# A change to a kernel

A Trainium2 kernel in raw Bass. Each change is traced through the code before it is run; then its result is given, and at the end why.

## The inputs

From the reference program:

~~~python
kernel_name = 'mk_macaron_d4_jaxref_r8_278f67'
~~~

The reference program's inputs, by name, type and shape:

~~~text
L0_attn_x: float32 [1, 2048, 128]
L0_attn_Wq: float32 [128, 1024]
L0_attn_Wk: float32 [128, 256]
L0_attn_Wv: float32 [128, 256]
L0_attn_Wconv: float32 [1536, 4]
L0_attn_Wa: float32 [128, 16]
L0_attn_Walpha: float32 [128, 16]
L0_attn_Wb: float32 [128, 4]
L0_attn_A_log: float32 [16]
L0_attn_dt_bias: float32 [16]
L0_attn_norm_w: float32 [64]
L0_attn_Wo: float32 [1024, 128]
L0_ffn_router_w: float32 [8, 128]
L0_ffn_router_b: float32 [8]
L0_ffn_expert_w: float32 [8, 128, 128]
L0_ffn_expert_b: float32 [8, 128]
L1_attn_W_in: float32 [128, 384]
L1_attn_b_in: float32 [384]
L1_attn_W_out: float32 [128, 128]
L1_attn_b_out: float32 [128]
L1_ffn_rw1: float32 [128, 128]
L1_ffn_rb1: float32 [128]
L1_ffn_rw2: float32 [128, 8]
L1_ffn_rb2: float32 [8]
L1_ffn_we1: float32 [8, 128, 512]
L1_ffn_be1: float32 [8, 512]
L1_ffn_we2: float32 [8, 512, 128]
L1_ffn_be2: float32 [8, 128]
L2_attn_guidance_trajectories: float32 [64, 128]
L2_ffn_router_gate: float32 [8, 128]
L2_ffn_w_gate: float32 [8, 512, 128]
L2_ffn_router_up: float32 [8, 128]
L2_ffn_w_up: float32 [8, 512, 128]
L2_ffn_router_down: float32 [8, 512]
L2_ffn_w_down: float32 [8, 128, 512]
L3_attn_a: float32 [128]
L3_attn_b: float32 [128]
L3_attn_w_out: float32 [128, 128]
L3_attn_b_out: float32 [128]
L3_ffn_router_w: float32 [128, 16]
L3_ffn_wg_r: float32 [16, 128, 32]
L3_ffn_wu_r: float32 [16, 128, 32]
L3_ffn_wd_r: float32 [16, 32, 128]
L3_ffn_wg_s: float32 [2, 128, 64]
L3_ffn_wu_s: float32 [2, 128, 64]
L3_ffn_wd_s: float32 [2, 64, 128]
~~~

## The kernel

This version passes the check below. Parts that the changes do not touch are left out, as marked.

~~~python
import numpy as np
import concourse.bass as bass
from concourse import mybir
from contextlib import ExitStack
F32 = mybir.dt.float32
BF16 = mybir.dt.bfloat16
ACT = mybir.ActivationFunctionType
ALU = mybir.AluOpType
AX = mybir.AxisListType
P = 128
D = 128
T = 2048
TB = 512
NB = T // TB
TPB = TB // P
# ... lines 16 to 18 left out
ROUTERS = 2
EXPERTS = 8
SLOT_TILES = 2 * TPB + EXPERTS - 1
# ... lines 22 to 25 left out
        self.sem, self.start = sem, LEAD
    def at(self, n):
        return n + (self.start + 1)
class Later:
    def __init__(self, counter, by):
        self.counter, self.by, self.sem = counter, by, counter.sem
    def at(self, n):
        return self.counter.at(n + self.by)
# ... lines 34 to 46 left out
        self.bank = [psum[:, b * TB:(b + 1) * TB] for b in range(8)]
# ... lines 48 to 506 left out
        at = (i * TPB + j) * ROUTERS + r
        return bass.IndirectOffsetOnAxis(ap=self.d.row[:, n, at:at + 1], axis=0)
    def pool_scatter(self, pool, n, first=0, end=4 * TPB, when=None):
        k, step = self.k, 0
        pool.wait_ge(self.placed.sem, self.placed.at(n))
        pool.wait_ge(self.tokens_out.sem, self.tokens_out.at(n))
        for step in range(first, end):
# ... lines 514 to 528 left out
        self.tiles, self.last, self.base = (t(n, [P, W]) for n in ("tiles", "last", "base"))
# ... lines 530 to 545 left out
        self.tiles, self.last, self.base = (t(n, [P, E]) for n in ("tiles", "last", "base"))
# ... lines 547 to 553 left out
        self.k, self.gather, self.mix, self.turn, self.add, self.added, self.passed = k, gather, mix, turn, add, added, passed
# ... lines 555 to 588 left out
        self.norm = Norm(k, st, self.xn, variance_bank=banks[0], later=norm_later, early=(stage in ("A1", "L1", "L2")),
                         centre_bank=centre_bank, copied_later=copied_later)
# ... lines 591 to 603 left out
    def pe(self, pe, step, n=0):
# ... lines 605 to 635 left out
    def act(self, act, step, n=0):
# ... lines 637 to 665 left out
    def dve(self, dve, step, n=0):
# ... lines 667 to 678 left out
class Opening:
# ... lines 680 to 688 left out
    def clear_slots(self, sp):
        k = self.k
        for rows in k.slot_rows + k.linear_rows[0] + k.linear_rows[1]:
            sp.dma_start(rows.rearrange("(t p) d -> p t d", p=P),
                         k.probs[:, 0:SLOT_TILES * D].rearrange("p (t d) -> p t d", d=D)).then_inc(k.stored, 16)
# ... lines 694 to 699 left out
    def dve(self, dve):
        k, left = self.k, self.expert_b
        dve.wait_ge(self.weights_here, 16)
        for part in range(3):
            dve.tensor_copy(k.expert_b_parts[:, part, :], left)
            dve.drain()
            if part < 2:
                dve.tensor_tensor(self.bias_rest[:, :], left, k.expert_b_parts[:, part, :], ALU.subtract)
                dve.drain()
                left = self.bias_rest[:, :]
# ... lines 710 to 719 left out
        for step in range(steps):
# ... lines 721 to 723 left out
        for step in range(steps):
# ... lines 725 to 727 left out
        for step in range(steps):
# ... lines 729 to 752 left out
def top1_ffn(k, w, loads=(), begun=False, follows=None, opening=None):
    nc, E = k.nc, 8
    with ExitStack() as s:
# ... lines 756 to 759 left out
        norm = Norm(k, st, xn, variance_bank=5)
        route = Route(k, st, "route", E, 1, 1, "all", rows, bias=w["router_b"])
        spread, scale, used = (k.counter(x) for x in ("spread", "scaled", "expert_used"))
        y_ready, x_done = k.counter("y_ready"), k.counter("x_done")
        spread_to = [k.bank[2], k.bank[3], k.bank[6]]
        bank_y = [k.bank[4], k.bank[7]]
        EXPERTS = NB * E
        block = s.enter_context(nc.Block())
        k.loads += len(loads)
        ahead = follows(k, st, later=NB, banks=(5,)) if follows else None
# ... lines 770 to 778 left out
        def _(pe):
# ... lines 780 to 808 left out
            def expert(n, e):
# ... lines 810 to 816 left out
                if e == 0 and n > 1:
                    pe.wait_ge(x_done.sem, x_done.at(n - 2))
# ... lines 819 to 875 left out
        def _(dve):
# ... lines 877 to 904 left out
            def add_to_x(n):
                dve.wait_ge(y_ready.sem, y_ready.at(n))
                xb = k.x[:, bass.ts(n, TB)]
                dve.scalar_tensor_tensor(xb, bank_y[n % 2], 0.5, xb, ALU.mult, ALU.add).then_inc(x_done.sem, 1)
# ... lines 909 to 919 left out
def sorted_silu_ffn(k, w, loads=(), begun=None, follows=None, leave=False):
    nc, C = k.nc, 4
    TILES, RING, LAST, AHEAD = SLOT_TILES, 6, NB * SLOT_TILES - 1, 2
    HIDDEN = (0, 3, 4)
    with ExitStack() as s:
# ... lines 925 to 933 left out
        norm = Norm(k, st, xn, early=True, centre_bank=5)
# ... lines 935 to 938 left out
        slots_turned, slots_out = k.counter("slots_turned"), k.counter("slots_out")
# ... lines 940 to 943 left out
        y_here, y_mixed, y_turned, x_done = (k.counter(x) for x in ("y_here", "y_mixed", "y_turned", "y_added"))
# ... lines 945 to 947 left out
        ahead = follows(k, st, later=NB, centre_bank=5, copied_later=NB, token_bank=5) if follows else None
# ... lines 949 to 959 left out
        def mix(dve, n):
            dve.wait_ge(y_here.sem, dma(y_here, 8 * (n + 1)))
            rows = y_back[:, :, :, :].rearrange("p i j d -> p (i j) d")
            share = d.share[:, n, :, :].rearrange("p i j -> p (i j)").unsqueeze(2).to_broadcast([P, 2 * TPB, D])
            dve.tensor_tensor(rows, rows, share, ALU.mult)
            dve.drain()
            dve.tensor_tensor(y_back[:, 0, :, :], y_back[:, 0, :, :], y_back[:, 1, :, :], ALU.add).then_inc(y_mixed.sem, 1)
        def turn_y(pe, n, bank):
            pe.wait_ge(y_mixed.sem, y_mixed.at(n))
            for j in range(TPB):
                mm = pe.transpose(bank[:, j * P:(j + 1) * P], y_back[:, 0, j, :], k.ident[:, :])
            mm.then_inc(y_turned.sem, 1)
        def add_to_x(dve, n, bank):
            xb = k.x[:, bass.ts(n, TB)]
            dve.wait_ge(y_turned.sem, y_turned.at(n))
            dve.scalar_tensor_tensor(xb, bank[:, :], 0.5, xb, ALU.mult, ALU.add).then_inc(x_done.sem, 1)
        @block.sync
        def _(sp):
            left = list(loads)
# ... lines 979 to 1027 left out
        def _(pool):
            def scatter(n, first, end):
                if n > 1 and first == 0:
                    for here in slots_here:
                        pool.wait_ge(here.sem, dma(here, n - 1))
                route.pool_scatter(pool, n, first, end)
# ... lines 1034 to 1052 left out
        def _(pe):
# ... lines 1054 to 1056 left out
            def prepare(n, step):
                if step == "centre":
                    pe.wait_ge(tok_out.sem, tok_out.at(n - 1))
                    norm.pe_centre(pe, n)
                elif step == "variance":
                    pe.wait_ge(route.placed.sem, route.placed.at(n - 1))
                    norm.pe_variance(pe, n)
                elif step == "spread":
                    norm.pe_spread(pe, n)
                elif step == "hidden":
                    pe.wait_ge(norm.normed.sem, norm.normed.at(n))
                    pe.matmul(k.bank[1][:, :], w["rw1"], xn[:, bass.ts(n, TB)], start=True, stop=True).then_inc(r_pre.sem, 1)
                elif step == "tokens":
                    turn_tokens(n)
                elif step == "logits":
                    pe.wait_ge(r_hid.sem, r_hid.at(n))
                    route.pe_logits(pe, w["rw2"], lambda j: router_hidden[:, j * P:(j + 1) * P])
                elif step == "by_token":
                    route.pe_by_token(pe, n)
                elif step == "rank":
                    route.pe_rank(pe, n)
            def turn_slots(n, group):
                g, a, b = groups[group]
                pe.wait_ge(slots_here[g].sem, dma(slots_here[g], n + 1))
                pe.wait_ge(slots_out.sem, slots_out.at(4 * n + g - 1))
                for t in range(a, b):
                    mm = pe.transpose(k.bank[2][:, (t - a) * P:(t - a + 1) * P], slots[:, t, :], k.ident[:, :])
                mm.then_inc(slots_turned.sem, 1)
            def first_layer(g):
# ... lines 1086 to 1090 left out
                if m % 4 == 0:
                    pe.wait_ge(slots_out.sem, slots_out.at(4 * n + m // 4))
# ... lines 1093 to 1107 left out
            def next_norm(n, step):
                if step == "centre":
                    pe.wait_ge(x_done.sem, x_done.at(n))
# ... lines 1111 to 1119 left out
            for n in range(NB):
                for m in range(TILES):
# ... lines 1122 to 1140 left out
                    elif m == 13 and n == NB - 1:
                        if ahead:
                            pe.wait_ge(ahead.norm.copied.sem, ahead.norm.copied.at(1))
                        pe.wait_ge(x_done.sem, x_done.at(NB - 3))
# ... lines 1145 to 1168 left out
        def _(act):
            def prepare(n, step):
                if step == "centre":
                    norm.act_square(act, n)
                elif step == "variance":
                    norm.act_deviation(act, n)
                elif step == "hidden":
                    act.wait_ge(r_pre.sem, r_pre.at(n))
                    act.activation(router_hidden[:, :], k.bank[1][:, :], ACT.Silu, bias=w["rb1"]).then_inc(r_hid.sem, 1)
                elif step == "tokens":
                    if n > 1:
                        act.wait_ge(put[n % 2].sem, dma(put[n % 2], 8 * (n // 2)))
                    route.act_tokens(act, n, k.bank[5])
                elif step == "logits":
                    route.act_logits_out(act, n)
                elif step == "second":
                    route.act_exp(act, n)
            def out_slots(n, group):
                g, a, b = groups[group]
                act.wait_ge(slots_turned.sem, slots_turned.at(4 * n + g))
                act.activation(turned[:, a:b, :].rearrange("p t c -> p (t c)"), k.bank[2][:, 0:(b - a) * P], ACT.Copy).then_inc(slots_out.sem, 1)
# ... lines 1190 to 1230 left out
        def _(dve):
            def prepare(n, step):
                if step == "invert":
                    norm.dve_invert(dve, n)
                elif step == "norm":
                    norm.dve_norm(dve, n)
                elif step == "first":
                    route.dve_first(dve, n)
                elif step == "second":
                    route.dve_second(dve, n)
# ... lines 1241 to 1294 left out
    k.passed({"router_pre": NB, "router_hidden": NB, "tokens_turned": NB, "tokens_out": NB, "slots_turned": 4 * NB,
              "slots_out": 4 * NB, "hidden_pre": NB * TILES, "hidden_done": NB * TILES * C, "y_ready": NB * TILES,
# ... lines 1297 to 1302 left out
    if leave:
        last = NB - 1
        return Leftover(k, lambda pool, first, end: gather(pool, last, first, end), lambda dve: mix(dve, last), lambda pe, bank: turn_y(pe, last, bank),
                        lambda dve, bank: add_to_x(dve, last, bank), x_done, mixed_passed)
    mixed_passed()
    return None
# ... lines 1309 to 1316 stand in the diff
        slots, ring, back = k.linear_slots, k.linear_out, k.linear_back
        turned = st("turned", [P, 2, 4, P])
        y = st("down_sum", [P, TPB, D])
        inter = k.probs[:, :].rearrange("p (b c t) -> p b c t", b=2, c=C)
        norm = Norm(k, st, xn, early=True, apart=True)
# ... lines 1322 to 1324 left out
        slots_turned, slots_out = k.counter("slots_turned"), k.counter("slots_out")
# ... lines 1326 to 1328 left out
        scaled, mixed, silu, product, inter_turned, inter_out = (
            k.counter("lin_" + x) for x in ("scaled", "mixed", "silu", "inter", "inter_turned", "inter_out"))
        down_made, down_used, y_turned, x_done = (k.counter(x) for x in ("lin_down_made", "lin_down_used", "lin_y_turned", "x_done"))
        block = s.enter_context(nc.Block())
        k.loads += len(loads)
        ahead = follows(k, st, later=0, banks=(7, 1), centre_bank=6, bank=7) if follows else None
        def dma(counter, n):
            return counter.start + 16 * n
        def group_of(n, r, g):
            return (n * ROUTERS + r) * 4 + g
        def group_after(n, m):
            r, t = divmod(m, SLOT_TILES)
            if t % 4 != 1:
                return None
            return (n, r, t // 4 + 1) if t // 4 < 3 else (n, 1, 0) if r == 0 else None
# ... lines 1344 to 1356 stand in the diff
                route.was_put(sp, r, n)
                if n > 0:
                    sp.wait_ge(slots_turned.sem, slots_turned.at(group_of(n - 1, r, 3)))
# ... lines 1360 to 1363 left out
            def store(n, m):
                i = n * TILES + m
                r, t = divmod(m, SLOT_TILES)
# ... lines 1367 to 1371 left out
            for r in range(ROUTERS):
                bring_slots(0, r)
            for n in range(NB):
# ... lines 1375 to 1381 left out
                if n + 1 < NB:
                    for r in range(1 if n == 0 else 0, ROUTERS):
# ... lines 1384 to 1390 left out
        def _(pool):
            def at_tile(n, m):
                pool.wait_ge(made.sem, made.at(n * TILES + m))
            def at_half(n, q):
                pool.wait_ge(down_made.sem, down_made.at(n * HALVES + q))
            def scatter(n, when):
                if n > 1:
                    for here in slots_here[0] + slots_here[1]:
                        pool.wait_ge(here.sem, dma(here, n - 1))
# ... lines 1400 to 1407 stand in the diff
                    if 4 * n + j > 1:
                        pool.wait_ge(inter_turned.sem, inter_turned.at(4 * n + j - 2))
# ... lines 1410 to 1414 left out
            late = begun.scattered < 4 * TPB
            if left:
                left.gather(pool, 0, TPB)
            route.pool_scatter(pool, 0, begun.scattered, 4 * TPB, lambda step: at_tile(0, step - begun.scattered))
# ... lines 1419 to 1428 stand in the diff
            experts = [[None] * SLOT_TILES for _ in range(ROUTERS)]
            def load_experts(n, r, a, b):
                pe.wait_ge(route.placed.sem, route.placed.at(n))
                pe.load(k.pe_tile_regs[r][a:b], d.tile_expert[0:1, n, r * 16 + a:r * 16 + b])
                experts[r][a:b] = [pe.snap(reg, min_val=0, max_val=EXPERTS - 1) for reg in k.pe_tile_regs[r][a:b]]
            def turn_slots(n, r, g):
                q = group_of(n, r, g)
# ... lines 1436 to 1441 stand in the diff
            def expand(n, m):
                i = n * TILES + m
                r, t = divmod(m, SLOT_TILES)
                q = group_of(n, r, t // 4)
                if t % 4 == 0:
# ... lines 1447 to 1453 stand in the diff
                    pe.wait_ge(left.added.sem, left.added.at(NB - 2))
                pe.matmul(k.bank[bank_of(n, m)][:, :], turned[:, q % 2, t % 4, :],
                          w["up" if r else "gate"][:, bass.ds(experts[r][t] * TB, TB)], start=True, stop=True).then_inc(made.sem, 1)
            def turn_inter(n, j):
                pe.wait_ge(product.sem, product.at(4 * n + j))
                if j == 0 and n < 2:
                    pe.wait_ge(route.tokens_out.sem, route.tokens_out.at(n + 2))
                elif (n, j) in ((2, 0), (NB - 1, TPB - 1)):
                    pe.wait_ge(x_done.sem, x_done.at(1 if n == 2 else 2))
                else:
                    pe.wait_ge(inter_out.sem, inter_out.at(4 * n + j - 1))
                for c in range(C):
                    mm = pe.transpose(k.bank[0][:, c * P:(c + 1) * P], back[:, j % 2, 0, c * P:(c + 1) * P], k.ident[:, :])
                mm.then_inc(inter_turned.sem, 1)
            def turn_y(n):
                pe.wait_ge(down_used.sem, down_used.at(n * HALVES + HALVES - 1))
                pe.wait_ge(inter_out.sem, inter_out.at((3, 7, 14, 15)[n]))
                for j in range(TPB):
                    mm = pe.transpose(k.bank[0][:, j * P:(j + 1) * P], y[:, j, :], k.ident[:, :])
                mm.then_inc(y_turned.sem, 1)
# ... lines 1474 to 1480 stand in the diff
                        norm.pe_centre(pe, 2)
# ... lines 1482 to 1488 stand in the diff
                    return
                if step == 0:
                    pe.wait_ge(norm.normed.sem, norm.normed.at(n))
                    route.pe_logits(pe, w["router_gate_up"], lambda j: xn[:, n * TB + j * P:n * TB + (j + 1) * P])
                elif step == 1:
                    route.pe_by_token(pe, n)
                elif step == 2:
# ... lines 1496 to 1518 stand in the diff
                if step:
# ... lines 1520 to 1527 left out
            def down(n, q):
# ... lines 1529 to 1544 stand in the diff
                if n == NB - 2 and ahead:
                    pe.wait_ge(ahead.second.normed.sem, ahead.second.normed.at(1))
                    pe.wait_ge(ahead.route.rows_ready.sem, ahead.route.rows_ready.at(0))
                pe.wait_ge(inter_out.sem, inter_out.at(4 * n + 3))
# ... lines 1549 to 1551 left out
                down_route.pe_logits(pe, *((w["router_down"][:, c, :], lambda j, c=c: inter[:, n % 2, c, j * P:(j + 1) * P])
                                           for c in range(C)))
            load_experts(0, 0, 0, SLOT_TILES)
            for step in range(3):
                route_block(1, step)
            turn_slots(0, 0, 0)
            for kind, n in PHASES:
# ... lines 1559 to 1574 stand in the diff
                            turn_inter(*turn_at[m])
                        if ahead and n == NB - 1:
                            host(m)
                else:
                    for q in range(HALVES):
# ... lines 1580 to 1593 stand in the diff
            def out_slots(n, r, g):
                q = group_of(n, r, g)
                act.wait_ge(slots_turned.sem, slots_turned.at(q))
                act.activation(turned[:, q % 2, 0:tiles_in(g), :].rearrange("p t c -> p (t c)"), k.bank[2][:, 0:tiles_in(g) * P],
                               ACT.Copy).then_inc(slots_out.sem, 1)
            def evict(n, m):
# ... lines 1600 to 1603 left out
                act.activation(ring[:, i % RING, :], k.bank[bank_of(n, m)][:, :], ACT.Copy).then_inc(evicted.sem, 1)
            def scale_gate(n, j):
                act.wait_ge(gathered[j % 2].sem, dma(gathered[j % 2], 4 * (2 * n + j // 2 + 1)))
                act.activation(back[:, j % 2, 0, :], back[:, j % 2, 0, :], ACT.Copy,
                               scale=d.share[:, n, 0, j * ROUTERS:j * ROUTERS + 1]).then_inc(scaled.sem, 1)
# ... lines 1609 to 1611 left out
            def out_inter(n, j):
                act.wait_ge(inter_turned.sem, inter_turned.at(4 * n + j))
# ... lines 1614 to 1622 stand in the diff
                    elif m == 8:
                        norm.act_deviation(act, 2)
            def route_block(n, step):
                if n == NB:
                    return
                if step == 0:
                    route.act_logits_out(act, n)
                elif step == 2:
                    if n > 1:
# ... lines 1632 to 1638 stand in the diff
                if step:
                    ahead.act(act, step)
                if m == 14:
                    ahead.second.act_square(act, 1)
                elif m == 16:
                    ahead.second.act_deviation(act, 1)
            for step in range(3):
                route_block(1, step)
            out_slots(0, 0, 0)
            for kind, n in PHASES:
                if kind == "expand":
                    if n == 1:
                        out_slots(1, 0, 0)
                    mix_at = mixing(n)
                    for m in range(TILES):
# ... lines 1654 to 1656 left out
                        prepare(n, m)
                        if m in mix_at:
# ... lines 1659 to 1666 stand in the diff
                    for q in range(HALVES):
# ... lines 1668 to 1677 stand in the diff
        @block.vector
        def _(dve):
            def mix(n, j):
                gate, gate_second, up, up_second = (back[:, j % 2, i, :] for i in range(4))
                share = lambda i, r: d.share[:, n, i, j * ROUTERS + r:j * ROUTERS + r + 1]
                dve.wait_ge(gathered[j % 2].sem, dma(gathered[j % 2], 4 * (2 * n + j // 2 + 1)))
                dve.tensor_scalar(up, up, share(0, 1), None, ALU.mult)
                dve.wait_ge(scaled.sem, scaled.at(4 * n + j))
                dve.scalar_tensor_tensor(gate, gate_second, share(1, 0), gate, ALU.mult, ALU.add).then_inc(mixed.sem, 1)
                dve.drain()
                dve.scalar_tensor_tensor(up, up_second, share(1, 1), up, ALU.mult, ALU.add)
                dve.drain()
            def multiply(n, j):
                dve.wait_ge(silu.sem, silu.at(4 * n + j))
# ... lines 1692 to 1698 stand in the diff
                for e in range(4):
                    share = down_route.comb[:, j, 4 * half + e:4 * half + e + 1]
                    here = from_bank[:, e * D:(e + 1) * D]
                    dve.drain()
                    if half == 0 and e == 0:
                        last = dve.tensor_scalar(y[:, j, :], here, share, None, ALU.mult)
                    else:
                        last = dve.scalar_tensor_tensor(y[:, j, :], here, share, y[:, j, :], ALU.mult, ALU.add)
                last.then_inc(down_used.sem, 1)
            def add_to_x(n):
                xb = k.x[:, bass.ts(n, TB)]
                dve.wait_ge(y_turned.sem, y_turned.at(n))
# ... lines 1711 to 1738 stand in the diff
                if step:
                    ahead.dve(dve, step)
# ... lines 1741 to 1744 left out
            route.dve_choose(dve, 1)
            for kind, n in PHASES:
# ... lines 1747 to 1765 stand in the diff
                            mix(*mixing_down(n)[q])
                            multiply(*mixing_down(n)[q])
                        if q == 3:
                            for earlier in range(q):
                                use_down(n, earlier)
                        if q > 2:
                            use_down(n, q)
            add_to_x(NB - 1)
# ... lines 1774 to 1776 left out
    if left:
        left.passed()
# ... lines 1779 to 1784 left out
    k.passed({"slots_turned": 4 * ROUTERS * NB, "slots_out": 4 * ROUTERS * NB, "lin_made": NB * TILES, "lin_evicted": NB * TILES,
              "lin_y_turned": NB, "x_done": NB, "lin_down_made": NB * HALVES, "lin_down_used": NB * HALVES})
    k.passed({"lin_" + x: 4 * NB for x in ("scaled", "mixed", "silu", "inter", "inter_turned", "inter_out")})
def shared_routed_ffn(k, w, loads=(), begun=None, follows=None):
    nc, C = k.nc, 4
    C1 = C + 1
    with ExitStack() as s:
# ... lines 1792 to 1797 left out
        norm = Norm(k, st, xn, variance_bank=7)
# ... lines 1799 to 1802 left out
        gate_scaled, used, x_done = k.counter("scaled"), k.counter("expert_used"), k.counter("x_done")
# ... lines 1804 to 1807 left out
        ahead = follows(k, st, later=0, banks=(7,)) if follows else None
# ... lines 1809 to 1812 left out
        def routed(i, step, last=NB - 1):
# ... lines 1814 to 1828 left out
        def _(pe):
# ... lines 1830 to 1843 left out
            def down(i):
                n, c = i // C1, i % C1
                pe.wait_ge(inter_ready.sem, inter_ready.at(i))
                if c == 0:
                    pe.wait_ge(x_done.sem, x_done.at(n - 1))
# ... lines 1849 to 1917 left out
        def _(dve):
# ... lines 1919 to 1928 left out
            def add_to_x(n):
                dve.wait_ge(used.sem, used.at(n * C1 + C))
                xb = k.x[:, n * TB:(n + 1) * TB]
                dve.scalar_tensor_tensor(xb, bank_y[:, :], 0.5, xb, ALU.mult, ALU.add).then_inc(x_done.sem, 1)
# ... lines 1933 to 1956 left out
def scan_attention(k, w, follows):
    nc = k.nc
    with ExitStack() as s:
# ... lines 1960 to 1963 left out
        norm = Norm(k, st, driven, variance_bank=5)
        tanh_done, scanned = k.counter("scan_input"), k.counter("scanned")
        y_ready, x_done = k.counter("y_ready"), k.counter("x_done")
        block = s.enter_context(nc.Block())
        ahead = follows(k, st, later=0, banks=(7, 7), centre_bank=3)
# ... lines 1969 to 1972 left out
        def _(pe):
            def project(n):
                pe.wait_ge(scanned.sem, scanned.at(n))
                pe.wait_ge(x_done.sem, x_done.at(n - 2))
# ... lines 1977 to 1983 left out
            pe.wait_ge(x_done.sem, x_done.at(0))
# ... lines 1985 to 2009 left out
        def _(dve):
# ... lines 2011 to 2015 left out
            def add_to_x(n):
                dve.wait_ge(y_ready.sem, y_ready.at(n))
                xb = k.x[:, n * TB:(n + 1) * TB]
                dve.scalar_tensor_tensor(xb, k.bank[2 + n % 2 * 4][:, :], w["b_out"], xb, ALU.add,
                                         ALU.add).then_inc(x_done.sem, 1)
# ... lines 2021 to 2040 left out
def window_attention(k, w, follows=None):
    nc, G, NT = k.nc, 64, T // P
    V = P + G
    with ExitStack() as s:
# ... lines 2045 to 2066 left out
        ahead = follows(k, junk_st, later=0, norm_later=0, banks=(7, 7), centre_bank=6, bank=7, token_bank=6)
# ... lines 2068 to 2070 left out
        def two_banks(b, at=0):
# ... lines 2072 to 2074 left out
        def of(t, b):
# ... lines 2076 to 2166 left out
        def _(act):
# ... lines 2168 to 2170 left out
            def deviate(b):
# ... lines 2172 to 2176 left out
                act.activation(of(rstd, b), of(var, b), ACT.Sqrt, scale=1.0 / D, bias=k.ln_eps[:, :]).then_inc(deviation.sem, 1)
            def magnitude(b):
# ... lines 2179 to 2183 left out
                act.activation(of(mag, b), of(mag_sq, b), ACT.Sqrt).then_inc(mag_ready.sem, 1)
            def exponentials(b):
                for t in range(TPB):
                    i = tile(b, t)
                    last = act.activation(parts[:, i, P:V], parts[:, i, P:V], ACT.Exp, scale=along[:, i:i + 1],
                                          accum_out=total[:, i:i + 1])
                last.then_inc(exped.sem, 1)
            def mix(b):
                act.wait_ge(sum_ready.sem, sum_ready.at(b))
                for t in range(TPB):
                    i = tile(b, t)
                    last = act.activation(mixed[:, i, :], two_banks(b)[:, t, 0:V], ACT.Copy, scale=wsum[:, i:i + 1])
                last.then_inc(mixed_ready.sem, 1)
# ... lines 2197 to 2225 left out
        def _(dve):
# ... lines 2227 to 2238 left out
            def normalise(b):
# ... lines 2240 to 2243 left out
                for t in range(TPB):
                    i = tile(b, t)
                    last = dve.tensor_scalar(xn[:, i, :], two_banks(b)[:, t, 0:V], rstd[:, i:i + 1], None, ALU.mult)
                last.then_inc(xn_ready.sem, 1)
# ... lines 2248 to 2250 left out
            def values(b):
# ... lines 2252 to 2259 left out
                for t in range(TPB):
                    i = tile(b, t)
                    last = dve.tensor_scalar(parts[:, i, P:V], parts[:, i, P:V], blend[:, i:i + 1], None, ALU.mult)
                last.then_inc(values_ready.sem, 1)
            def invert_sums(b):
# ... lines 2265 to 2267 left out
                dve.reciprocal(of(wsum, b), of(wsum, b)).then_inc(sum_ready.sem, 1)
            def add_to_x(b):
                dve.wait_ge(out_ready.sem, out_ready.at(b))
                xb = k.x[:, b * TB:(b + 1) * TB]
                dve.tensor_tensor(xb, k.bank[4][:, :], xb, ALU.add).then_inc(done.sem, 1)
# ... lines 2273 to 2316 left out
def softmax_attention(k, w, scratch, follows=None):
    nc = k.nc
    HEADS, HD, GH = 16, 8, 4
# ... lines 2320 to 2329 left out
    with ExitStack() as s:
# ... lines 2331 to 2342 left out
        norm = Norm(k, early, xn, early=True)
# ... lines 2344 to 2375 left out
        ahead = follows(k, Carve(k.big_low[:, 0:8 * TB]), later=0, banks=(1, 6), apart=6, token_bank=0, copied_later=NB) if follows else None
# ... lines 2377 to 2382 left out
        with nc.Block() as block:
# ... lines 2384 to 2472 left out
            def _(pool):
# ... lines 2474 to 2482 left out
                def split_max(i):
# ... lines 2484 to 2486 left out
                    left = neg_max[:, :]
                    for part in range(3):
                        pool.tensor_copy(max_parts[:, part * n:(part + 1) * n], left)
                        pool.drain()
                        if part < 2:
                            pool.tensor_tensor(max_rest[:, :], left, max_parts[:, part * n:(part + 1) * n], ALU.subtract)
                            pool.drain()
                            left = max_rest[:, :]
                    pool.drain().then_inc(max_split.sem, 1)
                def values(g):
# ... lines 2497 to 2499 left out
                    for half in range(2):
                        at = slice(half * KT // 2, (half + 1) * KT // 2)
                        last = pool.tensor_tensor(v_group[g % 2][:, at, :, 0:HD],
                                                  v_all[half][:, :, g * 32:(g + 1) * 32].rearrange("p t (h d) -> p t h d", d=HD),
                                                  bias.unsqueeze(1).to_broadcast([P, KT // 2, GH, HD]), ALU.add)
                    last.then_inc(v_ready.sem, 1)
# ... lines 2506 to 2538 left out
            def _(pe):
                def item(n, which):
# ... lines 2541 to 2551 left out
                    into = k.bank[2 + at % 4]
                    tokens = xn[:, n * TB:(n + 1) * TB]
                    if which < 2:
                        pe.matmul(into[:, :], w["row_k" if which == 0 else "row_q"], tokens, start=True, stop=True).then_inc(row_pre.sem, 1)
                    elif which < 4:
                        pe.matmul(into[:, :], w["qk"][:, which - 2, :], tokens, start=True, stop=True).then_inc(pre.sem, 1)
# ... lines 2558 to 2645 left out
                for i in range(STEPS):
                    for m in range(TILES_OF):
# ... lines 2648 to 2654 left out
                        if h == 2:
                            if kt == PROJECT_AT + 1 and more:
                                if i > 0:
                                    pe.wait_ge(x_done.sem, x_done.at(i - 1))
# ... lines 2659 to 2755 left out
            def _(dve):
# ... lines 2757 to 2761 left out
                def row_highest(m):
                    i, hp, qt, kb = pair_at(m)
                    dve.wait_ge(row_scores.sem, row_scores.at(m))
                    into = highest[:, i % 2, :, kb:kb + 1].rearrange("p (h q) o -> p h (q o)", q=TPB)[:, 2 * hp:2 * hp + 2, qt:qt + 1]
                    dve.tensor_reduce(into, k.row_pair[hp].rearrange("p (h t) -> p h t", h=2), AX.X, ALU.max).then_inc(row_max.sem, 1)
# ... lines 2767 to 2781 left out
                def add_to_x(i):
                    dve.wait_ge(y_ready.sem, y_ready.at(i))
                    xb = k.x[:, i % QB * TB:(i % QB + 1) * TB]
                    if i // QB < GROUPS - 1:
                        last = dve.tensor_tensor(xb, k.bank[7][:, :], xb, ALU.add)
                    else:
                        last = dve.scalar_tensor_tensor(xb, k.bank[7][:, :], w["out_bias"], xb, ALU.add, ALU.add)
                    last.then_inc(x_done.sem, 1)
# ... lines 2790 to 2836 left out
class GateTables:
# ... lines 2838 to 2910 left out
    def sp_keep(self, sp, i):
        sp.wait_ge(self.dve_step.sem, self.dve_step.at(3 * i + 2))
        for rows, t in zip(self.by_head, (self.since, self.steps)):
            sp.dma_start(rows[self.of(i), :, :].rearrange("c h t -> (c h) t"), t[:, i, :]).then_inc(self.rows_kept.sem, 16)
# ... lines 2915 to 2919 left out
class ChunkTiles:
    def __init__(self, k, scratch, by_head):
        G, R, HD, PAIRS = 4, 4, 64, 2
# ... lines 2923 to 2969 left out
    TILES, KTILE = 12, 8
    st = Carve(k.big_high[:, 0:TAPS_AT])
    ring = [st(f"xn{b}", [P, 3 + TB]) for b in range(2)]
    norm = Norm(k, st, None, ring=[xn[:, 3:] for xn in ring])
# ... lines 2974 to 3162 left out
def run_chunks(k, w, tables, tiles, follows):
    nc = k.nc
    G, R, HD, PAIRS = 4, 4, 64, 2
# ... lines 3166 to 3175 left out
     o_turned, oT_ready, y_ready, x_done) = (k.counter(n) for n in names)
# ... lines 3177 to 3191 left out
        ahead = follows(k, local, later=0, norm_later=0, banks=(7, 1), centre_bank=6, bank=4)
        ahead.second.bank0 = k.bank[0]
# ... lines 3194 to 3529 left out
            def add_to_x(c):
                dve.wait_ge(y_ready.sem, y_ready.at(c))
                xb = k.x[:, bass.ts(c, CH)]
                dve.tensor_tensor(xb, k.bank[7][:, 0:CH], xb, ALU.add).then_inc(x_done.sem, 1)
# ... lines 3534 to 3645 left out
            "before": np.triu(np.full((P, P), 1 / P, f), 1), "tile_no": np.tile(np.arange(16, dtype=f)[None], (P, 1)),
# ... lines 3647 to 3726 left out
    where, at = {}, 0
# ... lines 3728 to 3739 left out
        step = -(-cols // pieces) if cols > pieces * P else cols
# ... lines 3741 to 3748 left out
def build(nc, dram, where, x_in, x_out, stages=STAGES):
    with ExitStack() as stack:
# ... lines 3751 to 3778 left out
        k.centre, k.mean, k.ident, k.ln_eps, k.before, k.tile_no = (
            piece("const", n) for n in ("centre", "mean", "ident", "ln_eps", "before", "tile_no"))
# ... lines 3781 to 3808 left out
        here, weights_here, x_here, select_here = (stack.enter_context(nc.semaphore(n)) for n in (
# ... lines 3810 to 3914 left out
~~~

## The check

Each version is built for the chip and then run in the instruction-level simulator with its race detector on. The run must end, and the outputs must be finite and agree with the reference within bounds. A version can fail by a data race, a semaphore race, a deadlock, NaN or inf, wrong values, a read of memory that it has not written, or a refusal by the build. The simulator fills memory that was never written with NaN and refuses most reads of bytes that still belong to an earlier tile. The race detector takes semaphore waits and drains, with what follows from them, as order. Queue order serves between TensorE's matmuls and transposes, except in the row-tile case below; on another engine it does not order a compute instruction's write after an earlier compute instruction's read, whatever the distance. It also counts as data races, when nothing orders them, two engines on one PSUM bank and 32-partition quadrant, reads included; two matmuls from different row tiles of one tiling mode into one bank and quadrant; and two Pool instructions in which different Q7 cores both read or both write the same 16 partitions, the cores being counted from each operand's start partition. A wait on an engine's compute instruction covers its earlier compute instructions. Most reads of SBUF or PSUM bytes last written under another tensor's name are refused, padding included.

## Change 1, to the kernel above

~~~diff
--- before.py
+++ after.py
@@ -1309,8 +1309,9 @@
 def sorted_linear_ffn(k, w, loads=(), begun=None, follows=None, left=None):
     nc, C, HALVES, RING = k.nc, 4, 2 * TPB, 6
     TILES = ROUTERS * SLOT_TILES
+    ROUTE_AT, RANK_STEP = (-3, 0, 15, 0), (5, 5, 5, 7)
     PHASES = (("expand", 0), ("expand", 1), ("down", 0), ("expand", 2), ("down", 1), ("expand", 3), ("down", 2), ("down", 3))
-    BANKS = 5
+    BANKS, DOWN_BANKS, TURN_AFTER = 5, (3, 4, 5, 6, 7, 2), 5
     with ExitStack() as s:
         st = lambda name, shape, dt=F32: s.enter_context(nc.sbuf_tensor(k.fresh(name), shape, dt))
         xn, d = k.xn, k.linear_desk
@@ -1344,13 +1345,19 @@
         def tiles_in(g):
             return min(4, SLOT_TILES - 4 * g)
         def mixing(n):
-            return {12: (n - 1, 0), 17: (n - 1, 1), 25: (n - 1, 2)} if n > 0 else {}
+            at = {0: (), NB - 2: (14, 20, 27)}.get(n, (10, 18, 26))
+            return {m: (n - 1, j) for j, m in enumerate(at)}
         def mixing_down(n):
-            last = {3: (NB - 1, 0), 4: (NB - 1, 1), 6: (NB - 1, 2)} if n == NB - 2 else {}
-            return {1: (n, TPB - 1), **last}
+            last = {NB - 2: {2: (NB - 1, 0), 5: (NB - 1, 1)}, NB - 1: {0: (NB - 1, 2)}}
+            return {**last.get(n, {}), 1: (n, TPB - 1)}
+        def turning(n):
+            late = [mixing(n + 1)[m] for m in mixing(n + 1) if m + TURN_AFTER >= TILES] if n + 1 < NB else []
+            return {**{q + 1: of for q, of in mixing_down(n).items()}, **{0: of for of in late}}
         def bank_of(n, m):
-            return 3 + m % (3 if ahead and n == NB - 1 else BANKS)
-        last_half = lambda bank: max(q for q in range(HALVES) if 3 + q % BANKS == bank)
+            return 3 + (m + 2) % (3 if ahead and n == NB - 1 else BANKS)
+        def down_bank(n, q):
+            return DOWN_BANKS[(q + (2 if n == NB - 1 else 0)) % len(DOWN_BANKS)]
+        last_half = lambda n, bank: max(q for q in range(HALVES) if down_bank(n, q) == bank)
         @block.sync
         def _(sp):
             def bring_slots(n, r):
@@ -1400,8 +1407,8 @@
                 route.pool_scatter(pool, n, 0, 4 * TPB, when)
             def gather(n, when):
                 step = 0
-                for j, r in ((0, 0), (1, 0), (0, 1), (1, 1), (2, 0), (2, 1), (3, 0), (3, 1)):
-                    if j < 2:
+                for j, r in ((j, r) for j in range(TPB) for r in range(ROUTERS)):
+                    if j == 0:
                         for i in range(RING):
                             upto = [t for t in range(SLOT_TILES * (r + 1)) if t % RING == i]
                             pool.wait_ge(stored[i].sem, dma(stored[i], n * TILES // RING + len(upto)))
@@ -1419,10 +1426,11 @@
             scatter(1, lambda step: at_tile(0, 8 + step * 4 // 3 if late else 4 + step * 8 // 5))
             for n in range(1, NB):
                 gather(n - 1, lambda step: at_tile(n, min(2 * step, TILES - 1)))
-                if n + 1 < NB:
-                    scatter(n + 1, lambda step: at_half(n - 1, step // 2 - 1) if step > 1 else None)
                 if left and n == 1:
                     left.gather(pool, TPB, 2 * TPB)
+                    scatter(n + 1, lambda step: at_half(n - 1, step * 3 // 8))
+                elif n + 1 < NB:
+                    scatter(n + 1, lambda step: at_half(n - 1, step // 2 - 1) if step > 1 else None)
             gather(NB - 1, lambda step: at_half(NB - 2, step // 2 - 1) if step > 1 else None)
         @block.tensor
         def _(pe):
@@ -1436,6 +1444,8 @@
                 pe.wait_ge(slots_here[r][g].sem, dma(slots_here[r][g], n + 1))
                 if q > 0:
                     pe.wait_ge(slots_out.sem, slots_out.at(q - 1))
+                if n > 1 and (r, g) == (0, 1):
+                    pe.wait_ge(down_used.sem, down_used.at((n - 2) * HALVES + last_half(n - 2, 2)))
                 for t in range(tiles_in(g)):
                     mm = pe.transpose(k.bank[2][:, t * P:(t + 1) * P], slots[:, r, 4 * g + t, :], k.ident[:, :])
                 mm.then_inc(slots_turned.sem, 1)
@@ -1447,7 +1457,7 @@
                     pe.wait_ge(slots_out.sem, slots_out.at(q))
                 width = 3 if ahead and n == NB - 1 else BANKS
                 if m < BANKS and n > 1:
-                    pe.wait_ge(down_used.sem, down_used.at((n - 2) * HALVES + last_half(bank_of(n, m))))
+                    pe.wait_ge(down_used.sem, down_used.at((n - 2) * HALVES + last_half(n - 2, bank_of(n, m))))
                 if n == 1 or m >= width:
                     pe.wait_ge(evicted.sem, evicted.at(i - width))
                 if left and i == 2:
@@ -1474,7 +1484,7 @@
             def prepare(n, m):
                 if n == 2:
                     last_norm(m)
-                route_block(n + 1, m - (-3 if n == 0 else 11 if n == 2 else 0))
+                route_block(n + 1, m - ROUTE_AT[n])
                 if n == 0:
                     if m == 6:
                         pe.wait_ge(route.tokens_out.sem, route.tokens_out.at(1))
@@ -1482,7 +1492,7 @@
                     elif m == 8:
                         pe.wait_ge(route.placed.sem, route.placed.at(1))
                         norm.pe_variance(pe, 2)
-                    elif m == 10:
+                    elif m == 12:
                         norm.pe_spread(pe, 2)
             def route_block(n, step):
                 if n == NB:
@@ -1496,23 +1506,23 @@
                     if n > 1:
                         pe.wait_ge(norm.copied.sem, norm.copied.at(n))
                     route.pe_tokens(pe, n, k.bank[0], xn)
-                elif step == 5:
+                elif step == RANK_STEP[n]:
                     route.pe_rank(pe, n)
             def last_norm(m):
-                if m == 1:
-                    turn_y(0)
-                elif left and m == 3:
+                if left and m == 1:
                     pe.wait_ge(down_route.shifted.sem, down_route.shifted.at(0))
                     left.turn(pe, k.bank[1])
-                elif m == 5:
+                elif m == 6:
+                    turn_y(0)
+                elif m == 8:
                     if left:
                         left.wait(pe)
                     pe.wait_ge(x_done.sem, x_done.at(0))
                     norm.pe_centre(pe, 3)
-                elif m == 7:
+                elif m == 10:
                     pe.wait_ge(down_route.shifted.sem, down_route.shifted.at(0))
                     norm.pe_variance(pe, 3)
-                elif m == 9:
+                elif m == 13:
                     norm.pe_spread(pe, 3)
             def host(m):
                 step = {5: "centre", 8: "variance", 11: "spread", 15: "logits", 17: "by_token", 24: "turn"}.get(m)
@@ -1529,16 +1539,19 @@
                 j, half = divmod(q, 2)
                 if half == 0:
                     pe.wait_ge(inter_out.sem, inter_out.at(4 * n + j))
-                if q >= BANKS:
-                    pe.wait_ge(down_used.sem, down_used.at(n * HALVES + q - BANKS))
+                bank = down_bank(n, q)
+                if q >= len(DOWN_BANKS):
+                    pe.wait_ge(down_used.sem, down_used.at(n * HALVES + q - len(DOWN_BANKS)))
                 elif n == NB - 1:
-                    pe.wait_ge(down_used.sem, down_used.at((n - 1) * HALVES + last_half(3 + q)))
+                    pe.wait_ge(down_used.sem, down_used.at((n - 1) * HALVES + last_half(n - 1, bank)))
+                elif bank == 2:
+                    pe.wait_ge(slots_out.sem, slots_out.at(group_of(n + 2, 0, 0) if n + 2 < NB else group_of(NB - 1, 1, 3)))
                 else:
-                    into = [m for m in range(TILES) if bank_of(n + 1, m) == 3 + q]
+                    into = [m for m in range(TILES) if bank_of(n + 1, m) == bank]
                     if into:
                         pe.wait_ge(evicted.sem, evicted.at((n + 1) * TILES + into[-1]))
                 for c in range(C):
-                    mm = pe.matmul(k.bank[3 + q % BANKS][:, :], inter[:, n % 2, c, j * P:(j + 1) * P],
+                    mm = pe.matmul(k.bank[bank][:, :], inter[:, n % 2, c, j * P:(j + 1) * P],
                                    w["down"][:, c, half * TB:(half + 1) * TB], start=(c == 0), stop=(c == C - 1))
                 mm.then_inc(down_made.sem, 1)
             def down_logits(n):
@@ -1559,16 +1572,16 @@
                 if kind == "expand":
                     if n == 1:
                         turn_slots(1, 0, 0)
-                    turn_at = {m + 3: of for m, of in mixing(n).items()}
+                    turn_at = {m + TURN_AFTER: of for m, of in mixing(n).items()}
                     for m in range(TILES):
-                        if m in (3, 7, 11):
-                            load_experts(n, 1, (m - 3) // 4 * 5, (m - 3) // 4 * 5 + 5)
-                        elif m in (20, 24, 28) and n + 1 < NB:
-                            load_experts(n + 1, 0, (m - 20) // 4 * 5, (m - 20) // 4 * 5 + 5)
+                        if m < SLOT_TILES and m % 2 == 0:
+                            load_experts(n, 1, m, min(m + 2, SLOT_TILES))
+                        elif n == 0 and m >= SLOT_TILES and m % 2:
+                            load_experts(1, 0, m - SLOT_TILES, min(m - SLOT_TILES + 2, SLOT_TILES))
                         if group_after(n, m):
                             turn_slots(*group_after(n, m))
                         expand(n, m)
-                        if n == 3 and m == 2:
+                        if n == 3 and m == 6:
                             turn_y(1)
                         prepare(n, m)
                         if m in turn_at:
@@ -1580,14 +1593,16 @@
                         if q == 3:
                             down_logits(n)
                         down(n, q)
+                        if n + 2 < NB and q < 5:
+                            load_experts(n + 2, 0, 3 * q, 3 * q + 3)
+                        if n + 2 < NB and q == 1:
+                            turn_slots(n + 2, 0, 0)
                         if q == 3:
                             down_route.pe_by_token(pe, n)
                         elif q == 0 and n == NB - 1:
                             turn_y(n - 1)
-                        if q == 6 and n + 2 < NB:
-                            turn_slots(n + 2, 0, 0)
-                        if q - 1 in mixing_down(n):
-                            turn_inter(*mixing_down(n)[q - 1])
+                        if q in turning(n):
+                            turn_inter(*turning(n)[q])
             turn_y(NB - 1)
         @block.scalar
         def _(act):
@@ -1614,9 +1629,9 @@
                 act.activation(inter[:, n % 2, :, j * P:(j + 1) * P], k.bank[0][:, :].rearrange("p (c t) -> p c t", c=C),
                                ACT.Copy).then_inc(inter_out.sem, 1)
             def prepare(n, m):
-                if n == 2 and m in (5, 7):
-                    (norm.act_square if m == 5 else norm.act_deviation)(act, 3)
-                route_block(n + 1, m - (-3 if n == 0 else 11 if n == 2 else 0))
+                if n == 2 and m in (8, 10):
+                    (norm.act_square if m == 8 else norm.act_deviation)(act, 3)
+                route_block(n + 1, m - ROUTE_AT[n])
                 if n == 0:
                     if m == 6:
                         norm.act_square(act, 2)
@@ -1632,7 +1647,7 @@
                         for r in range(ROUTERS):
                             route.was_put(act, r, n - 2)
                     route.act_tokens(act, n, k.bank[0])
-                elif step == 3:
+                elif step == RANK_STEP[n] - 2:
                     route.act_exp(act, n)
             def host(m):
                 step = {5: "square", 8: "deviation", 15: "logits", 19: "exp", 24: "rows"}.get(m)
@@ -1659,8 +1674,8 @@
                             scale_gate(*mix_at[m])
                         if m - 1 in mix_at:
                             silu_gate(*mix_at[m - 1])
-                        if m - 3 in mix_at:
-                            out_inter(*mix_at[m - 3])
+                        if m - TURN_AFTER in mix_at:
+                            out_inter(*mix_at[m - TURN_AFTER])
                         if ahead and n == NB - 1:
                             host(m)
                 else:
@@ -1668,10 +1683,10 @@
                         if q == 3:
                             down_route.act_logits_out(act, n)
                             down_route.act_exp(act, n)
-                        if q == 6 and n + 2 < NB:
+                        if q == 1 and n + 2 < NB:
                             out_slots(n + 2, 0, 0)
-                        if q - 1 in mixing_down(n):
-                            out_inter(*mixing_down(n)[q - 1])
+                        if q in turning(n):
+                            out_inter(*turning(n)[q])
                         if q in mixing_down(n):
                             scale_gate(*mixing_down(n)[q])
                             silu_gate(*mixing_down(n)[q])
@@ -1692,7 +1707,7 @@
                 dve.tensor_tensor(back[:, j % 2, 0, :], back[:, j % 2, 0, :], back[:, j % 2, 2, :], ALU.mult).then_inc(product.sem, 1)
             def use_down(n, q):
                 j, half = divmod(q, 2)
-                from_bank = k.bank[3 + q % BANKS]
+                from_bank = k.bank[down_bank(n, q)]
                 dve.wait_ge(down_made.sem, down_made.at(n * HALVES + q))
                 if q == 0 and n > 0:
                     dve.wait_ge(y_turned.sem, y_turned.at(n - 1))
@@ -1711,28 +1726,26 @@
                 dve.scalar_tensor_tensor(xb, k.bank[0][:, :], 0.5, xb, ALU.mult, ALU.add).then_inc(x_done.sem, 1)
             def prepare(n, m):
                 if n == 2:
-                    if m == 1:
+                    if left and m == 1:
+                        left.add(dve, k.bank[1])
+                    elif m == 6:
                         add_to_x(0)
-                    elif left and m == 2:
-                        left.mix(dve)
-                    elif left and m == 4:
-                        left.add(dve, k.bank[1])
-                    elif m == 7:
+                    elif m == 10:
                         norm.dve_invert(dve, 3)
-                    elif m == 9:
+                    elif m == 13:
                         norm.dve_norm(dve, 3)
-                step = m - (-3 if n == 0 else 11 if n == 2 else 0)
+                step = m - ROUTE_AT[n]
                 if n + 1 < NB:
                     if step == 1:
                         route.dve_choose(dve, n + 1)
-                    elif step == 4:
+                    elif step == RANK_STEP[n + 1] - 1:
                         route.dve_weigh(dve, n + 1)
-                    elif step == 5:
+                    elif step == RANK_STEP[n + 1]:
                         route.dve_place(dve, n + 1)
                 if n == 0:
                     if m == 8:
                         norm.dve_invert(dve, 2)
-                    elif m == 10:
+                    elif m == 12:
                         norm.dve_norm(dve, 2)
             def host(m):
                 step = {9: "invert", 12: "norm", 18: "choose", 20: "weigh"}.get(m)
@@ -1747,19 +1760,21 @@
                 if kind == "expand":
                     mix_at = mixing(n)
                     for m in range(TILES):
-                        prepare(n, m)
-                        if n == 3 and m == 2:
-                            add_to_x(1)
                         if m in mix_at:
                             mix(*mix_at[m])
                         if m - 2 in mix_at:
                             multiply(*mix_at[m - 2])
+                        prepare(n, m)
+                        if n == 3 and m == 6:
+                            add_to_x(1)
                         if ahead and n == NB - 1:
                             host(m)
                 else:
                     for q in range(HALVES):
                         if n == NB - 1 and q == 1:
                             add_to_x(n - 1)
+                        if left and n == 0 and q == 2:
+                            left.mix(dve)
                         if q == 3:
                             down_route.dve_weights(dve, n)
                         if q in mixing_down(n):
~~~

### Trace

1. The diff, hunk by hunk.
- Constants: `ROUTE_AT`, `RANK_STEP`, `DOWN_BANKS = (3, 4, 5, 6, 7, 2)` and `TURN_AFTER = 5`. Bank 2 joins the down banks.
- `mixing`, `mixing_down`, a new `turning`; `bank_of` shifted by 2; `down_bank`; `last_half` by phase.
- Pool: gather order made j-major, stored waits only at j == 0; `left.gather` moved before scatter 2, which gets `at_half(n - 1, step * 3 // 8)` when `left`.
- PE `turn_slots`: a `down_used` wait for bank 2. `expand`: new `last_half` argument. `prepare`, `last_norm`, `RANK_STEP`: steps moved.
- PE `down`: banks and waits. Expand loop: `load_experts` moved. Down loop: `turn_slots(n + 2, 0, 0)` from q == 6 to q == 1, `turn_inter` by `turning`.
- ACT: norm and exp steps, `out_inter` at +5, `out_slots` at q == 1.
- DVE: `use_down` bank, moved norm steps, `left.mix` into down 0, mixing before `prepare`.

2. Numbers: NB = 4, TPB = 4, SLOT_TILES = 15, TILES = 30, HALVES = 8. PE order is expand 0, expand 1, down 0, expand 2, down 1, expand 3, down 2, down 3. `at(n)` is `n + start + 1`, so a wait at index q needs item q finished.

3. Down banks. For n = 0..2, q = 0..7 gives 3,4,5,6,7,2,3,4; for n = 3 it gives 5,6,7,2,3,4,5,6. Does n = 3 overwrite an unread half of n = 2? `last_half(2, bank)` for q = 0..5 is 2,3,4,5,6,7, each matching the previous holder, and q = 6, 7 wait for q - 6 of their own phase, on the same bank. This closes.

4. Expand after down. `bank_of(2, m)` for m = 0..4 is 5,6,7,3,4, with `last_half(0, ...)` 2,3,4,6,7. For n = 3 with `ahead` it is 5,3,4 for m = 0..2, whose waits are halves 2,6,7 of down 1. Does the lookahead host reach banks 6 and 7 while down 1 is still being read there? By m = 2 the PE has waited for half 7, and the host begins at m = 5. Closed by `down_used.at((n - 2) * HALVES + last_half(n - 2, bank_of(n, m)))`.

5. Bank 2 as slots and as a down bank. Down q = 5 waits for `slots_out.at(group_of(n + 2, 0, 0))`, the last copy out of bank 2; for n = 2 it waits for group (3, 1, 3). Coming back, `turn_slots` for (r, g) == (0, 1) and n > 1 waits for `last_half(n - 2, 2)` = 5. PE writes and the ACT and DVE reads are ordered here. The Trainium skill's PSUM page says TensorE against another engine on one bank and quadrant is an error unless synchronised; these waits synchronise it.

6. The bank 2 arrangement makes the position of `turn_slots(n + 2, 0, 0)` matter. New PE code in down 0, trip q = 1: `down(0, 1)`, then `load_experts(2, 0, 3, 6)`, then `turn_slots(2, 0, 0)`. Its first line is `pe.wait_ge(slots_here[r][g].sem, dma(slots_here[r][g], n + 1))`, that is slots_here[0][0] at start + 48. What raises it? SP's `bring_slots(2, 0)`, which begins with `route.was_put(sp, r, n)`, waiting for block 2's scattered rows of router 0.

7. Who scatters block 2? Pool, at loop trip n = 1: first `gather(0, ...)` paced by tiles of expand 1, all before down 0, then `scatter(2, ...)`. With `left` the pacing is `at_half(0, step * 3 // 8)`; otherwise `at_half(0, step // 2 - 1) if step > 1`. `at_half` is `pool.wait_ge(down_made.sem, down_made.at(n * HALVES + q))`.

8. Pacing by hand over 16 steps.
- `step * 3 // 8`: steps 0–2 give half 0, 3–5 half 1, 6–7 half 2, 8–10 half 3, 11–13 half 4, 14–15 half 5.
- `step // 2 - 1`: steps 2–3 half 0, 4–5 half 1, 6–7 half 2, up to half 6 at steps 14–15.

The old placement after q = 6 agrees with that maximum of 6.

9. Does the order of routers inside the scatter save it? The decode of a step is left out. The index `(i * TPB + j) * ROUTERS + r` shows two choices, four token tiles and two routers, so eight puts belong to router 0. Even if they all come first, the eighth is step 7, which waits for half 2 under either pacing. Any other order puts the eighth later. So router 0's rows cannot all be scattered before `down_made` counts half (0, 2).

10. Who makes half 2? `down(0, 2)` on PE, issued after the q = 1 trip. PE executes its stream in order, and it stands at the `slots_here` wait inside `turn_slots(2, 0, 0)`. The cycle is: PE waits for slots_here, SP waits for the put, Pool waits for `down_made` (0, 2), and that needs PE. Can only group 0 arrive early? `was_put` stands before the loads in `bring_slots`, and group 0 holds sorted slots that any token tile may fill. The body of `was_put` and the call of `when` are left out; the lambda takes a step and the printed callers pace each step by it.

11. Does another engine free PE? ACT's `out_slots(2, 0, 0)` at q == 1 waits for `slots_turned`, which PE has not raised. DVE reaches q = 3 and needs `down_made` 2 and the logits by token, both later on PE. Nothing raises slots_here otherwise.

12. Remaining places. Multi-turn `turn_inter`: `turning(1)` turns (2, 2) at q = 0, from `mixing(3)` at m = 26, wait, `mixing(3)` belongs to expand 3. Correction: `turning(n)` takes `mixing(n + 1)`, and for n = 2 the late entry is (2, 2) at 26 + 5 = 31, turned at q = 0 of down 2; for n = 1 it is (1, 2) at 27 + 5 = 32, turned at q = 0 of down 1. Both precede the half that reads them (j = 2, q = 4). The gather's stored waits at j == 0 cover all tiles for both routers before any j > 0 step, since j = 0 is visited first for r = 0 and r = 1.

13. Weighing: the bank handovers close. The cycle of step 10 does not depend on timing and is met in down 0, the first down phase. The only uncertainty is in the unprinted pacing and put-wait lines. The forecast is a run that stops with PE, SP and Pool waiting on each other.

Verdict before the run: it deadlocks (chance of passing: 12 in 100).

### Result

The version deadlocked.

~~~text
DeadlockException: Deadlock detected!
simulate(): machine quiescent with 13 timeline(s) still parked — deadlock:
  Core 0: PE waits for SP, SP waits for PL, PL waits for PE.
  The program has branches, so an instruction said to be still to come may never run.
  Core 0: PE is stuck at I-24952 (EventSemaphore, just before kernel.py:1450): gka_z_out_or_slots_here_0 (Sem205) is 168 and must be >= 184. SP I-23261 (DMACopy, kernel.py:1369) would add 16, but comes 1 instruction after I-23260, where SP is stuck; 5 more instructions would add to it.
  Core 0: SP is stuck at I-23260 (EventSemaphore, 
~~~

## Trying a fix

Step 10's cycle: PE needs slots_here_0 at 184, has 168; SP waits on Pool, Pool on PE. Turn must follow paced puts, precede bank 2's half 5: q == 4, pacing capped there. A similar slip: `turn_y(2)` awaits (3, 2), turned later; the shift also moves bank 5 off `i == 2`, where PE waits for `left.added`.

~~~diff
--- before.py
+++ after.py
@@ -1355,5 +1355,5 @@
             return {**{q + 1: of for q, of in mixing_down(n).items()}, **{0: of for of in late}}
         def bank_of(n, m):
-            return 3 + (m + 2) % (3 if ahead and n == NB - 1 else BANKS)
+            return 3 + (m + (2 if n > 1 else 0)) % (3 if ahead and n == NB - 1 else BANKS)
         def down_bank(n, q):
             return DOWN_BANKS[(q + (2 if n == NB - 1 else 0)) % len(DOWN_BANKS)]
@@ -1429,7 +1429,7 @@
                 if left and n == 1:
                     left.gather(pool, TPB, 2 * TPB)
-                    scatter(n + 1, lambda step: at_half(n - 1, step * 3 // 8))
+                    scatter(n + 1, lambda step: at_half(n - 1, min(step * 3 // 8, 4)))
                 elif n + 1 < NB:
-                    scatter(n + 1, lambda step: at_half(n - 1, step // 2 - 1) if step > 1 else None)
+                    scatter(n + 1, lambda step: at_half(n - 1, min(step // 2 - 1, 4)) if step > 1 else None)
             gather(NB - 1, lambda step: at_half(NB - 2, step // 2 - 1) if step > 1 else None)
         @block.tensor
@@ -1596,9 +1596,9 @@
                         if n + 2 < NB and q < 5:
                             load_experts(n + 2, 0, 3 * q, 3 * q + 3)
-                        if n + 2 < NB and q == 1:
+                        if n + 2 < NB and q == 4:
                             turn_slots(n + 2, 0, 0)
                         if q == 3:
                             down_route.pe_by_token(pe, n)
-                        elif q == 0 and n == NB - 1:
+                        elif q == 2 and n == NB - 1:
                             turn_y(n - 1)
                         if q in turning(n):
@@ -1684,5 +1684,5 @@
                             down_route.act_logits_out(act, n)
                             down_route.act_exp(act, n)
-                        if q == 1 and n + 2 < NB:
+                        if q == 4 and n + 2 < NB:
                             out_slots(n + 2, 0, 0)
                         if q in turning(n):
~~~

Half 4 is issued before the slot wait, so every paced put can proceed; ACT copies bank 2 out before half 5. `turn_y(2)` at q == 2 follows (3, 2) and precedes (3, 3), which waits for `x_done`. Expands 0 and 1 keep the old banks, so bank 5 is again first written at `i == 2`, behind the wait for `left.added`. Left-out norm and routing lines, whose steps the change moved, could still hide a race. Chance of passing: 77 in 100.

The patched version passed the check.

The run bears out that the cycle is gone, and the patch cures it; the patched version was not run on a chip. The caps allow for a left-out put order. That the wait at `i == 2` guards bank 5 is inferred from left-out lines, so that hunk is not proven. The `turn_y` move rests on printed waits. Neither was tested alone. Given up: the turn at `q == 1`, the shift in expands 0 and 1, and pacing past half 4.

## Why change 1 failed

The increments that a PE wait counts may need, of PE's own stream, only work that PE issues before that wait; this follows from in-order issue and the `at_half` waits. Before the change `q == 6` stood behind the highest paced half. By the code the same rule condemns `turn_y(2)` at q = 0, safe while (3, 2) was turned in down 2. By the code, a chip would hang on the same waits (not run).

The trace in hindsight. Steps 6 to 10 decided it, and the message bears them out: it settles that SP does wait for Pool and Pool for PE, which steps 9 and 10 had left open with the bodies of `was_put` and the scatter.

Step 11 is false: "DVE reaches q = 3". `mixing_down(0)` is {1: (0, 3)}, so DVE stops at q = 1 in `mix(0, 3)` on `scaled`; ACT's `scale_gate(0, 3)` stands after `out_slots(2, 0, 0)`, where ACT is parked. Step 12's "`turning(1)` turns (2, 2) at q = 0" is false and corrected there: it is (1, 2).

Step 13's "the bank handovers close" misses bank 0. In down 3 `turn_y(2)` at q = 0 waits for `inter_out.at(14)`, that is (3, 2), which PE turns only at q = 1, so by the printed code PE would also stop there. The run stopped earlier, on the other cycle; the patched version makes that call at `q == 2`. The trace also did not ask what the shifted `bank_of` does to the wait at `i == 2`; no run shows a fault there.

To carry over. When a wait is moved earlier on one engine's stream, or its producer later, follow its producers through every engine and count the pacing waits: the increments that the wait counts must need, of that same stream, only work issued before the wait.
